# A change to a kernel

A Trainium2 kernel in raw Bass. Each change is traced through the code before it is run; then its result is given, and at the end why.

## The inputs

From the reference program:

~~~python
kernel_name = 'mk_macaron_d2_jaxref_r8_58c84e'
~~~

The reference program's inputs, by name, type and shape:

~~~text
L0_attn_x: float32 [32, 256, 128]
L0_attn_W_qkv: float32 [384, 128]
L0_attn_b_qkv: float32 [384]
L0_ffn_router_w: float32 [128, 8]
L0_ffn_w1: float32 [8, 128, 512]
L0_ffn_b1: float32 [8, 512]
L0_ffn_w2: float32 [8, 512, 128]
L0_ffn_b2: float32 [8, 128]
L0_ffn_gamma: float32 [8, 128]
L0_ffn_beta: float32 [8, 128]
L1_attn_w_q: float32 [128, 1024]
L1_attn_w_k: float32 [128, 1024]
L1_attn_w_v: float32 [128, 1024]
L1_attn_w_o: float32 [1024, 128]
L1_attn_rel_bias_table: float32 [32, 16]
L1_ffn_w_gate: float32 [352, 128]
L1_ffn_w_up: float32 [352, 128]
L1_ffn_w_down: float32 [128, 352]
~~~

## The kernel

This version passes the check below. Parts that the changes do not touch are left out, as marked.

~~~python
from contextlib import ExitStack
import numpy as np
import concourse.bass as bass
import concourse.mybir as mybir
F32 = mybir.dt.float32
F16 = mybir.dt.float16
I32 = mybir.dt.int32
U32 = mybir.dt.uint32
ALU = mybir.AluOpType
ACT = mybir.ActivationFunctionType
AX = mybir.AxisListType
P = 128
D = 128
SEQ = 256
BATCH = 32
TOKENS = BATCH * SEQ
TILES = TOKENS // P
GT = 4
GROUPS = TILES // GT
GN = GT * P
SEQ_TILES = SEQ // P
GROUP_SEQS = GN // SEQ
# ... lines 23 to 41 left out
    def sb(self, name, shape, dtype=F32):
        return self.stack.enter_context(self.nc.sbuf_tensor(self.prefix + name, shape, dtype))
    def ps(self, name, shape, dtype=F32):
        return self.stack.enter_context(self.nc.psum_tensor(self.prefix + name, shape, dtype))
    def sem(self, name):
        self.sems.append(self.stack.enter_context(self.nc.semaphore(self.prefix + name)))
        return self.sems[-1]
class Chain:
    def __init__(self, eng, sem):
        self.eng, self.sem, self.n = eng, sem, 0
# ... lines 52 to 71 left out
        self.rows, self.eps = rows, eps
# ... lines 73 to 79 left out
        for part in range(first_part, self.PARTS):
# ... lines 81 to 133 left out
        val = m.sb("val", [P, GT, D])
# ... lines 135 to 142 left out
        v_ps = m.ps("v_ps", [P, GT, D])
        s_ps = [m.ps(f"s_ps{b}", [P, 512]) for b in range(GROUP_SEQS)]
        o_ps = m.ps("o_ps", [P, GT, D])
        loaded = m.sem("loaded")
# ... lines 147 to 150 left out
        q_done, k_done, v_done = m.sem("q_done"), m.sem("k_done"), m.sem("v_done")
        q_ready, k_ready, v_ready = m.sem("q_ready"), m.sem("k_ready"), m.sem("v_ready")
        s_done, s_ready = m.sem("s_done"), m.sem("s_ready")
# ... lines 154 to 266 left out
            def outputs(i):
                pe.wait_ge(v_ready, i + 1)
                pe.wait_ge(o_free, i + 1)
                for b in range(GROUP_SEQS):
                    pe.wait_ge(s_ready, i * GROUP_SEQS + (b + 1))
                    t = b * SEQ_TILES
                    pe.matmul(o_ps[:, t, :], sT[:, b, 0:P], val[:, t, :], start=True, stop=True)
                    pe.matmul(o_ps[:, t + 1, :], sT[:, b, P:2 * P], val[:, t, :], start=True, stop=False)
                    ins = pe.matmul(o_ps[:, t + 1, :], sT[:, b, 2 * P:3 * P], val[:, t + 1, :], start=False, stop=True)
                ins.then_inc(o_done, 1)
# ... lines 277 to 288 left out
EXPERTS = 8
D_FF = 512
CHUNKS = D_FF // P
TOP_K = 2
# ... lines 293 to 295 left out
BLOCK_ROWS = BLOCK_TILES * P
REGION = TOKENS + BLOCK_ROWS
# ... lines 298 to 300 left out
SET = 2
SET_TILES = SET * BLOCK_TILES
SETS = -(-(TOKENS * TOP_K // BLOCK_ROWS + EXPERTS - 1) // (2 * SET)) * 2
# ... lines 304 to 308 left out
RING = 4
# ... lines 310 to 339 left out
        before = m.sb("before", [P, P], F16)
# ... lines 341 to 353 left out
        both = m.sb("both", [P, STEP, EXPERTS], F16)
# ... lines 355 to 375 left out
        loaded, link = m.sem("loaded"), m.sem("link")
# ... lines 377 to 385 left out
        def step_pairs(eng, pair, behind_first=None):
# ... lines 387 to 595 left out
        slot = [m.sb(f"slot{b}", [P, SET_TILES], U32) for b in range(RING)]
# ... lines 597 to 608 left out
        o_ps = [m.ps(f"o_ps{b}", [P, SET_TILES, D]) for b in range(2)]
        link, z_turned, high_ready, low_ready = m.sem("link"), m.sem("z_turned"), m.sem("high_ready"), m.sem("low_ready")
# ... lines 611 to 628 left out
        def early(n, first):
            return isinstance(n, int) and n < first
# ... lines 631 to 870 left out
class Combine:
    HALVES = 2
    HALF = GT // HALVES
    def __init__(self, x_res, routes, dram_results):
        self.x_res, self.gate = x_res, routes["gate"]
# ... lines 876 to 899 left out
    def weigh_second(self, act, i, first=0):
# ... lines 901 to 907 left out
    def add_first(self, v, i, first=0):
# ... lines 909 to 916 left out
    def add_second(self, eng, i, first=0):
# ... lines 918 to 923 left out
    def add(self, v, i, first=0):
# ... lines 925 to 944 left out
        self.scale = mem.sb(name + "_scale", [P, self.blocks])
# ... lines 946 to 977 left out
class Fp4Stream:
# ... lines 979 to 981 left out
        self.scale = mem.sb(name + "_scale", [P, self.blocks])
# ... lines 983 to 990 left out
        return v.tensor_reduce(self.peak, self.blocked(src), AX.X, ALU.max, apply_absolute_value=True)
# ... lines 992 to 999 left out
    def divide(self, eng, src, part=0, parts=1):
        at, size, blocks = self.width // parts * part, self.width // parts, self.blocks // parts
# ... lines 1002 to 1004 left out
    def size(self, act, sized, part=0, parts=1):
        at, size = self.width // parts * part, self.width // parts
        return act.activation(sized, self.ratio[:, at:at + size], ACT.Abs, scale=STEP_SCALE)
    def round_up(self, v, sized, part=0, parts=1):
        at, size = self.width // parts * part, self.width // parts
        return v.scalar_tensor_tensor(self.steps[:, at:at + size], sized, ROUND, self.ratio[:, at:at + size], ALU.max, ALU.add)
    def round_back(self, v, sized, part=0, parts=1):
        at, size = self.width // parts * part, self.width // parts
        steps = self.steps[:, at:at + size]
        return v.scalar_tensor_tensor(steps, sized, ROUND, steps, ALU.max, ALU.subtract, reverse1=True)
    def rescale(self, eng, out, part=0, parts=1):
        at, size, blocks = self.width // parts * part, self.width // parts, self.blocks // parts
        scale = self.scale[:, part * blocks:(part + 1) * blocks]
# ... lines 1018 to 1022 left out
        self.w_up_gate, self.w_down, self.ident, self.a = w_up_gate, w_down, ident, a
        self.rows = m.sb("rows", [P, self.HALVES + INNER])
        self.quant = Fp4(m, "w", self.HALVES + INNER)
        self.t_ps = [m.ps(f"w_ps{n}", [P, CHUNK_COUNT * P]) for n in range(3)]
        self.loaded, self.zeroed, self.quantised = m.sem("w_loaded"), m.sem("w_zeroed"), m.sem("w_quantised")
        self.turned, self.kept = m.sem("w_turned"), m.sem("w_kept")
# ... lines 1029 to 1050 left out
        for c, (at, size) in enumerate(INNER_CHUNKS):
# ... lines 1052 to 1063 left out
def fp4_ffn(nc, name, x_res, ident, w_up_gate, w_down, ln, raw_there, out_dram, attention):
    with ExitStack() as stack:
# ... lines 1066 to 1079 left out
        o_ps = m.ps("o_ps", [P, GT, D])
        size_ps = m.ps("size_ps", [P, PAIR, 512])
        HALVES = GT // PAIR
        HALF_W = PAIR * INNER
# ... lines 1084 to 1109 left out
        def _(v):
# ... lines 1111 to 1123 left out
            def hidden(i, half):
# ... lines 1125 to 1128 left out
                at = half * HALF_W
# ... lines 1130 to 1147 left out
            def add_output(i):
                v.wait_ge(o_done, i + 1)
                xg = x_res[:, bass.ds(i * GT, GT), :]
                v.scalar_tensor_tensor(xg, o_ps[:], 0.5, xg, ALU.mult, ALU.add).then_inc(o_free, 1)
# ... lines 1152 to 1239 left out
        def _(act):
# ... lines 1241 to 1311 left out
            last = GROUPS - 1
# ... lines 1313 to 1321 left out
        def _(pe):
# ... lines 1323 to 1368 left out
            def body(i):
                ahead, behind = there(i, 1), there(i, -1)
# ... lines 1371 to 1395 left out
            last = GROUPS - 1
# ... lines 1397 to 1401 left out
HEADS = 16
D_HEAD = 64
# ... lines 1404 to 1406 left out
QUAD = 4
QUADS = HEADS // QUAD
PROBS = 8
SCORES = 4
TURNS = 8
NEGS = 4
# ... lines 1413 to 1427 stand in the diff
BY_VECTOR, BY_POOL = range(2)
SPLIT_BY = (BY_VECTOR, BY_POOL, BY_VECTOR, BY_POOL, BY_VECTOR, BY_POOL, BY_VECTOR, BY_POOL)
DISTANCES = 2 * SEQ
class PositionBias:
    def __init__(self, nc, m, bias, a):
        self.bias, self.a = bias, a
        self.vec_dram = nc.dram_tensor("bias_by_distance", (HEADS, DISTANCES), F32, kind="Internal").ap()
# ... lines 1435 to 1439 left out
        self.loaded, self.picked, self.kept = m.sem("table_loaded"), m.sem("picked"), m.sem("vec_kept")
        self.written, self.skewed, self.bias_ready = m.sem("vec_written"), m.sem("skewed"), m.sem("bias_ready")
    def load(self, sp):
        sp.dma_start(self.table[:], self.a["bias_table"]).then_inc(self.loaded, 16)
        sp.dma_start(self.bucket_of[:], self.a["bucket_of"]).then_inc(self.loaded, 16)
# ... lines 1445 to 1447 left out
    def skew(self, sp):
        sp.wait_ge(self.written, 16)
        for t in range(SEQ_TILES):
            src = bass.AP(self.vec_dram.tensor, t * P, [[1, P], [DISTANCES, HEADS], [1, SEQ]])
            sp.dma_start(self.reversed[:, t, :, :], src).then_inc(self.skewed, 16)
    def pick(self, pe):
        pe.wait_ge(self.loaded, 32)
        pe.matmul(self.vec_ps[0:HEADS, :], self.table[:], self.bucket_of[:], start=True, stop=True).then_inc(self.picked, 1)
    def keep(self, act):
        act.wait_ge(self.picked, 1)
        act.activation(self.vec[:], self.vec_ps[0:HEADS, :], ACT.Copy).then_inc(self.kept, 1)
    def turn_round(self, act):
        act.wait_ge(self.skewed, 16 * SEQ_TILES)
        for t in range(SEQ_TILES):
            act.activation(self.bias[:, t, :, :], self.reversed[:, t, :, ::-1], ACT.Copy).then_inc(self.bias_ready, 1)
# ... lines 1463 to 1466 left out
def combine_and_prepare(nc, name, x_res, ident, bias, w_up_gate, w_down, norms, combine, a):
    with ExitStack() as stack:
        m = Memory(nc, stack, name)
        weights = Fp4Weights(m, w_up_gate, w_down, ident, a)
# ... lines 1471 to 1526 left out
class AttentionWeights:
    LOADS = 16 * 4
# ... lines 1529 to 1558 stand in the diff
        total = [m.sb(f"total{b}", [P, SEQ_TILES]) for b in range(PROBS)]
        inverse = [m.sb(f"inverse{b}", [P, SEQ_TILES]) for b in range(PROBS)]
# ... lines 1561 to 1571 stand in the diff
        s_done = [m.sem(f"s_done{h}") for h in range(2)]
        max_ready, part_high = m.sem("max_ready"), [m.sem(f"part_high{h}") for h in range(2)]
        part_low = [m.sem(f"part_low{h}") for h in range(2)]
# ... lines 1575 to 1633 stand in the diff
            return (i, k + n) if k + n < GROUP_UNITS else (i + 1, k + n - GROUP_UNITS)
        def unit_before(i, k, n):
# ... lines 1636 to 1643 stand in the diff
            per_round = SPLIT_BY.count(split_by(k))
            rounds = GROUP_UNITS // SPLIT_ROUND
            return i * (rounds * per_round) + (k // SPLIT_ROUND * per_round + SPLIT_BY[:k % SPLIT_ROUND + 1].count(split_by(k)))
        def turn_use(i, k):
            return i * (GROUP_UNITS // TURNS) + (k // TURNS + 1)
        def follows(i, g):
            return (i, g + 1) if g + 1 < QUADS else (i + 1, 0)
        def early(i, k, n):
# ... lines 1652 to 1677 stand in the diff
            def group(i):
                keep_keys(i)
                for k in range(GROUP_UNITS):
                    turn_parts(i, k)
            group(0)
            loop_groups(sp, 1, GROUPS, group)
        @block.vector
        def _(v):
            chain = Chain(v, link)
            def statistics_behind(i):
                v.wait_ge(o_added[1], i + 1)
                v.sem_inc(max_begun, 1)
# ... lines 1690 to 1696 stand in the diff
                for t in range(SEQ_TILES):
                    ins = v.tensor_tensor_reduce(neg[k % NEGS][:, t, :], s_ps[k % SCORES][:, t, :], bias[:, t, h, :], -1.0, HUGE,
                                                 ALU.add, ALU.min, neg_max[k % NEGS][:, t:t + 1])
                ins.then_inc(max_ready, 1)
            def invert(i, k):
                v.wait_ge(exp_ready, i * GROUP_UNITS + (k + 1))
                v.reciprocal(inverse[k % PROBS][:], total[k % PROBS][:]).then_inc(inverse_ready, 1)
            def low_part(i, k):
                v.wait_ge(part_high[BY_VECTOR], split_use(i, k))
                for t in range(SEQ_TILES):
# ... lines 1707 to 1717 stand in the diff
                    .then_inc(act_taken, 1)
            def take_queries(i, g, n):
# ... lines 1720 to 1742 stand in the diff
                    if k > 0 and split_by(k - 1) == BY_VECTOR:
# ... lines 1744 to 1759 stand in the diff
            norms.statistics(v, chain, None, first_part=1)
            v.scalar_tensor_tensor(shift[:], norms.mv[:, :, 0], -1.0, norms.rstd[:], ALU.mult, ALU.mult).then_inc(stats_ready, 1)
            for of in (Q, K):
# ... lines 1763 to 1776 stand in the diff
                body(i, False, True)
            body(GROUPS - 1, False, False)
            last = GROUPS - 1
            for b in range(GROUP_SEQS):
                add_output(last, b)
            statistics_behind(last)
        @block.scalar
        def _(act):
            def normalise(i):
                for r in range(GT):
                    t = bass.ds(i * GT + r, 1)
                    ins = act.activation(z[:, r:r + 1, :], x_res[:, t, :], ACT.Identity, bias=shift[:, t], scale=norms.rstd[:, t])
                ins.then_inc(z_ready, 1)
            def high_part(i, k):
                act.wait_ge(normalised, split_use(i, k))
                if not early(i, k, PROBS):
                    act.wait_ge(turned[k % TURNS], 16 * turn_use(i, k - PROBS))
                act.activation(parts[k % PROBS][:, HIGH, :, :], prob[k % PROBS][:], ACT.Copy).then_inc(part_high[BY_POOL], 1)
            def exponent(i, k):
                act.wait_ge(max_ready, i * GROUP_UNITS + (k + 1))
                if not early(i, k, PROBS):
                    act.wait_ge(part_low[split_by(k)], split_use(i, k) - SPLIT_BY.count(split_by(k)))
                for t in range(SEQ_TILES):
                    ins = act.activation(prob[k % PROBS][:, t, :], neg[k % NEGS][:, t, :], ACT.Exp, bias=neg_max[k % NEGS][:, t:t + 1],
                                         scale=-1.0, accum_out=total[k % PROBS][:, t:t + 1])
                ins.then_inc(exp_ready, 1)
# ... lines 1803 to 1831 stand in the diff
                        exponent(*unit_behind(i, k, 2))
# ... lines 1833 to 1856 stand in the diff
            for i in range(1, GROUPS - 1):
                body(i, False, True)
            body(GROUPS - 1, False, False)
            last = GROUPS - 1
# ... lines 1861 to 1868 stand in the diff
                pool.wait_ge(inverse_ready, i * GROUP_UNITS + (k + 1))
                if not early(i, k, PROBS):
                    pool.wait_ge(turned[k % TURNS], 16 * turn_use(i, k - PROBS))
                pool.sem_inc(taken, 1)
                pool.tensor_scalar(scaled_inverse[k % PROBS][:], inverse[k % PROBS][:], PROB_SCALE, None, ALU.mult)
                for t in range(SEQ_TILES):
# ... lines 1875 to 1877 left out
            def normalise(i, k):
                pool.wait_ge(inverse_ready, i * GROUP_UNITS + (k + 1))
# ... lines 1880 to 1888 left out
            def body(i, ahead):
                for k in range(1, GROUP_UNITS, 2):
# ... lines 1891 to 1894 left out
                    for n in (3, 2):
                        before = unit_before(i, k, n)
# ... lines 1897 to 1906 left out
        def _(pe):
            def turn_z(i):
                pe.wait_ge(z_ready, i + 1)
                if not first_group(i):
                    pe.wait_ge(act_taken, z_number(i) - 1)
                for r in range(GT):
                    ins = pe.transpose(act_ps[:, r * P:(r + 1) * P], z[:, r, :], ident[:])
                ins.then_inc(act_done, 1)
            def three_passes(out, lhsT, rhs, start=True, stop=True):
                pe.matmul(out, lhsT[0], rhs[0], start=start, stop=False)
                pe.matmul(out, lhsT[0], rhs[1], start=False, stop=False)
                return pe.matmul(out, lhsT[1], rhs[0], start=False, stop=stop)
            def project(out, g, use):
# ... lines 1920 to 1928 stand in the diff
                pe.wait_ge(act_taken, first_number(i, g, n) - 1)
                if g == 2 and n == 0:
                    pe.wait_ge(key_ready, i * 16 + 16)
                project(act_ps[:], g, FIRST_BANK[n]).then_inc(act_done, 1)
            def project_second(i, g, n):
                number = second_number(i, g, n)
                if not (isinstance(number, int) and number == 1):
# ... lines 1936 to 1943 stand in the diff
                if b == 0:
                    pe.wait_ge(act_taken, first_number(i, g, PAIR_SLOTS[pair]))
                    pe.wait_ge(v_taken, second_number(i, g, PAIR_SLOTS[pair]))
                if not early(i, k, SCORES):
                    pe.wait_ge(max_ready, i * GROUP_UNITS + (k + 2 - SCORES))
                toks = slice(b * SEQ, (b + 1) * SEQ)
                for t in range(SEQ_TILES):
                    rows = slice(b * SEQ + t * P, b * SEQ + (t + 1) * P)
                    for h in range(2):
                        half = slice(h * D_HEAD, (h + 1) * D_HEAD)
                        ins = pe.matmul(s_ps[(k + h) % SCORES][:, t, :], qkT[g % 2][half, Q, pair, rows], qkT[g % 2][half, K, pair, toks],
                                        start=True, stop=True)
# ... lines 1956 to 2022 stand in the diff
    def __init__(self, m, x_res, ident, x_dram, ident_dram):
        self.x_res, self.ident, self.x_dram, self.ident_dram = x_res, ident, x_dram, ident_dram
        self.ident_in = m.sem("ident_in")
        self.x_in = [m.sem(f"x_in{n}") for n in range(STREAM_PARTS)]
    def load_part(self, eng, n):
        per = TILES // STREAM_PARTS
        eng.dma_start(self.x_res[:, n * per:(n + 1) * per, :], self.x_dram[:, n * per:(n + 1) * per, :]).then_inc(self.x_in[n], 16)
    def load_ident(self, eng):
        eng.dma_start(self.ident[:], self.ident_dram).then_inc(self.ident_in, 16)
# ... lines 2032 to 2035 left out
def build(nc, a, out):
    x_dram = a["x"].rearrange("(t p) d -> p t d", p=P)
    out_dram = out.rearrange("(t p) d -> p t d", p=P)
    with ExitStack() as stack:
        m = Memory(nc, stack, "top_", clears=False)
        x_res = m.sb("x_res", [P, TILES, D])
        ident = m.sb("ident", [P, P])
# ... lines 2043 to 2088 left out
def layouts(w):
    def c(a):
        return np.ascontiguousarray(a)
    return {
# ... lines 2093 to 2098 left out
        "w2": c(w["L0_ffn_w2"].reshape(EXPERTS, CHUNKS, P, D).transpose(2, 0, 1, 3)),
# ... lines 2100 to 2102 left out
        "w_up": c(w["L1_ffn_w_up"]),
        "w_down": c(w["L1_ffn_w_down"]),
# ... lines 2105 to 2111 stand in the diff
def kernel(**inputs):
    import concourse.bacc as bacc
# ... lines 2114 to 2123 left out
~~~

## The check

Each version is built for the chip and then run in the instruction-level simulator with its race detector on. The run must end, and the outputs must be finite and agree with the reference within bounds. A version can fail by a data race, a semaphore race, a deadlock, NaN or inf, wrong values, a read of memory that it has not written, or a refusal by the build. The simulator fills memory that was never written with NaN and refuses most reads of bytes that still belong to an earlier tile. The race detector takes semaphore waits and drains, with what follows from them, as order. Queue order serves between TensorE's matmuls and transposes, except in the row-tile case below; on another engine it does not order a compute instruction's write after an earlier compute instruction's read, whatever the distance. It also counts as data races, when nothing orders them, two engines on one PSUM bank and 32-partition quadrant, reads included; two matmuls from different row tiles of one tiling mode into one bank and quadrant; and two Pool instructions in which different Q7 cores both read or both write the same 16 partitions, the cores being counted from each operand's start partition. A wait on an engine's compute instruction covers its earlier compute instructions. Most reads of SBUF or PSUM bytes last written under another tensor's name are refused, padding included.

## Change 1, to the kernel above

~~~diff
--- before.py
+++ after.py
@@ -1413,15 +1413,15 @@
 OUTPUT_LAG = 7
 Z_SCALE = 2.0 ** 8
 A_SCALE = 2.0 ** 4
-B_SCALE = 2.0 ** 4
 VALUE_SCALE = 2.0 ** 4
 PROB_SCALE = 2.0 ** 15
 QUAD_PAIRS = QUAD // 2
 Q, K, V = range(3)
-FIRST_BANK = ((Q, 0), (V, 0), (Q, 1), (V, 2))
-SECOND_BANK = ((K, 0), (V, 1), (K, 1), (V, 3))
 PAIR_SLOTS = (0, 2)
-VALUE_SLOTS = (1, 3)
+FIRST_VALUE, SECOND_VALUE = 1, 3
+FIRST_SLOTS, SECOND_SLOTS = (0, 1, 2), (0, 2, 3)
+FIRST_BANK = ((Q, 0), (V, 0), (Q, 1), None)
+SECOND_BANK = ((K, 0), None, (K, 1), (V, 1))
 UNITS = GROUP_SEQS * QUAD
 GROUP_UNITS = QUADS * UNITS
 SPLIT_ROUND = 8
@@ -1529,30 +1529,30 @@
     def __init__(self, m, a):
         self.a = a
         self.wqk = m.sb("wqk", [P, 2, HEADS // 2, D])
-        self.wvT = m.sb("wvT", [P, HEADS // 2, D])
+        self.wv = m.sb("wv", [P, HEADS * D_HEAD])
         self.wo = m.sb("wo", [P, HEADS // 2, D])
         self.loaded = m.sem("attention_loaded")
     def load(self, sp):
         sp.dma_start(self.wqk[:, Q], self.a["wq"]).then_inc(self.loaded, 16)
         sp.dma_start(self.wqk[:, K], self.a["wk"]).then_inc(self.loaded, 16)
-        sp.dma_start(self.wvT[:], self.a["wvT"]).then_inc(self.loaded, 16)
+        sp.dma_start(self.wv[:], self.a["wv"]).then_inc(self.loaded, 16)
         sp.dma_start(self.wo[:], self.a["wo"]).then_inc(self.loaded, 16)
     def wait(self, eng):
         eng.wait_ge(self.loaded, self.LOADS)
 def bias_attention(nc, name, x_res, ident, bias, norms, weights, raw_done):
     with ExitStack() as stack:
         m = Memory(nc, stack, name)
-        wqk, wvT, wo = weights.wqk, weights.wvT, weights.wo
+        wqk, wv, wo = weights.wqk, weights.wv, weights.wo
         wqk_high = m.sb("wqk_high", [P, 2, HEADS // 2, D], F16)
         wqk_low = m.sb("wqk_low", [P, 2, HEADS // 2, D], F16)
-        b_high = m.sb("b_high", [P, HEADS, D], F16)
-        b_low = m.sb("b_low", [P, HEADS, D], F16)
+        wv_high = m.sb("wv_high", [P, HEADS * D_HEAD], F16)
+        wv_low = m.sb("wv_low", [P, HEADS * D_HEAD], F16)
         z = m.sb("z", [P, GT, D])
         shift = m.sb("shift", [P, TILES])
         zT = m.sb("zT", [P, 2, GN], F16)
         keyT = m.sb("keyT", [P, 2, GN], F16)
         qkT = [m.sb(f"qkT{b}", [P, 2, QUAD_PAIRS, GN]) for b in range(2)]
-        val = [m.sb(f"val{b}", [P, 2, GT, QUAD * D], F16) for b in range(2)]
+        val = [m.sb(f"val{b}", [P, 2, GT, QUAD * D_HEAD], F16) for b in range(2)]
         neg = [m.sb(f"neg{b}", [P, SEQ_TILES, SEQ]) for b in range(NEGS)]
         neg_max = [m.sb(f"neg_max{b}", [P, SEQ_TILES]) for b in range(NEGS)]
         prob = [m.sb(f"prob{b}", [P, SEQ_TILES, SEQ]) for b in range(PROBS)]
@@ -1561,11 +1561,12 @@
         parts = [m.sb(f"parts{b}", [P, 2, SEQ_TILES, SEQ], F16) for b in range(PROBS)]
         probT = [m.sb(f"probT{b}", [P, 2, SEQ_TILES, SEQ_TILES, P], F16) for b in range(TURNS)]
         scaled_inverse = [m.sb(f"scaled_inverse{b}", [P, SEQ_TILES]) for b in range(PROBS)]
-        outT = [m.sb(f"outT{b}", [P, SEQ]) for b in range(GROUP_SEQS)]
+        ctxT = [m.sb(f"ctxT{b}", [P, SEQ]) for b in range(2)]
         s_ps = [m.ps(f"s_ps{b}", [P, SEQ_TILES, SEQ]) for b in range(SCORES)]
-        o_ps = [m.ps(f"o_ps{b}", [P, 2, SEQ]) for b in range(GROUP_SEQS)]
+        ctx_ps = m.ps("ctx_ps", [P, 2, SEQ])
+        o_ps = m.ps("o_ps", [P, GROUP_SEQS, SEQ_TILES, D])
         act_ps = m.ps("act_ps", [P, 512])
-        v_ps = m.ps("v_ps", [P, QUAD * D])
+        v_ps = m.ps("v_ps", [P, 512])
         link = m.sem("link")
         stats_ready, z_ready, act_done, act_taken = m.sem("stats_ready"), m.sem("z_ready"), m.sem("act_done"), m.sem("act_taken")
         v_done, v_high, v_taken = m.sem("v_done"), m.sem("v_high"), m.sem("v_taken")
@@ -1575,59 +1576,56 @@
         turned = [m.sem(f"turned{b}") for b in range(TURNS)]
         o_read, normalised, taken = m.sem("o_read"), m.sem("normalised"), m.sem("taken")
         exp_ready, inverse_ready = m.sem("exp_ready"), m.sem("inverse_ready")
-        o_kept, o_turned, o_added = ([m.sem(f"{key}{b}") for b in range(GROUP_SEQS)] for key in ("o_kept", "o_turned", "o_added"))
+        ctx_kept, mixed = m.sem("ctx_kept"), m.sem("mixed")
+        o_added = [m.sem(f"o_added{b}") for b in range(GROUP_SEQS)]
         qk_high, qk_low = m.sem("qk_high"), m.sem("qk_low")
-        b_done, b_high_kept, b_low_kept = m.sem("b_done"), m.sem("b_high_kept"), m.sem("b_low_kept")
+        wv_half, wv_ready = m.sem("wv_half"), m.sem("wv_ready")
         carried = m.sem("carried")
         high_ready, key_ready = m.sem("high_ready"), m.sem("key_ready")
         max_begun = m.sem("max_begun")
         block = stack.enter_context(nc.Block())
-        ACT_LEAD, ACT_USES = 1 + QUAD_PAIRS, QUADS * QUAD + 1
-        SECOND_LEAD, SECOND_USES = QUAD_PAIRS, QUADS * QUAD
-        QUAD_VALUES = len(VALUE_SLOTS)
-        Z_BEHIND, Z_UNIT = (2, 0), 2 * UNITS
+        PER_QUAD = len(FIRST_SLOTS)
+        FIRST_LEAD, FIRST_USES = 1 + QUAD_PAIRS, QUADS * PER_QUAD + 1
+        SECOND_LEAD, SECOND_USES = QUAD_PAIRS, QUADS * PER_QUAD
+        Z_QUAD, Z_UNIT = 2, 2 * UNITS + 5
+        VALUE_DOWN = VALUE_SCALE / (Z_SCALE * A_SCALE)
         OUT_SCALE = 1.0 / (PROB_SCALE * VALUE_SCALE)
         HIGH, LOW = range(2)
-        def value(g, part, n):
-            return val[g % 2][:, part, n, :]
+        SEQ_PAIRS = QUADS * QUAD_PAIRS
+        def value(g, part, seq):
+            return val[g % 2][:, part, seq * SEQ_TILES:(seq + 1) * SEQ_TILES, :].rearrange("p t d -> p (t d)")
         def last_group(i):
             return isinstance(i, int) and i == GROUPS - 1
         def first_group(i):
             return isinstance(i, int) and i == 0
         def unmade(i, g, n):
             return sum(slot <= n for slot in PAIR_SLOTS) if last_group(i) and g == QUADS - 1 else 0
-        def behind_z(i, g, n):
-            return 1 if (g, n) > Z_BEHIND and not last_group(i) else 0
+        def behind_z(i, g):
+            return 1 if g > Z_QUAD and not last_group(i) else 0
         def first_made(i, g, n):
-            return i * ACT_USES + (ACT_LEAD + g * QUAD + n + 1 + behind_z(i, g, n) - unmade(i, g, n))
+            return i * FIRST_USES + (FIRST_LEAD + g * PER_QUAD + FIRST_SLOTS.index(n) + 1 + behind_z(i, g) - unmade(i, g, n))
         def second_made(i, g, n):
-            return i * SECOND_USES + (SECOND_LEAD + g * QUAD + n + 1 - unmade(i, g, n))
+            return i * SECOND_USES + (SECOND_LEAD + g * PER_QUAD + SECOND_SLOTS.index(n) + 1 - unmade(i, g, n))
         def z_number(i):
-            return 1 if first_group(i) else (i - 1) * ACT_USES + (ACT_LEAD + Z_BEHIND[0] * QUAD + Z_BEHIND[1] + 2)
+            return 1 if first_group(i) else (i - 1) * FIRST_USES + (FIRST_LEAD + (Z_QUAD + 1) * PER_QUAD + 1)
         def first_number(i, g, n):
-            if n in VALUE_SLOTS:
+            if n == FIRST_VALUE:
                 return first_made(i, g, n)
             if g > 0:
                 return first_made(i, g - 1, n)
             return 2 + PAIR_SLOTS.index(n) if first_group(i) else first_made(i - 1, QUADS - 1, n)
         def second_number(i, g, n):
-            if n in VALUE_SLOTS:
+            if n == SECOND_VALUE:
                 return second_made(i, g, n)
             if g > 0:
                 return second_made(i, g - 1, n)
             return 1 + PAIR_SLOTS.index(n) if first_group(i) else second_made(i - 1, QUADS - 1, n)
-        def high_number(i, g, n):
-            return i * (QUADS * QUAD_VALUES + 1) + (1 + g * QUAD_VALUES + VALUE_SLOTS.index(n) + 1 + behind_z(i, g, n))
+        def high_number(i, g):
+            return i * (QUADS + 1) + (1 + g + 1 + behind_z(i, g))
         def high_z_number(i):
-            return 1 if first_group(i) else (i - 1) * (QUADS * QUAD_VALUES + 1) + (1 + Z_BEHIND[0] * QUAD_VALUES + 1)
-        def second_high_number(i, g, n):
-            return i * (QUADS * QUAD_VALUES) + (g * QUAD_VALUES + VALUE_SLOTS.index(n) + 1)
-        def a_heads(n):
-            first = n // 2 * 2 * QUAD + n % 2
-            return slice(first, n // 2 * 2 * QUAD + 2 * QUAD, 2)
-        FOLD_ORDER = (2, 3, 0, 1)
-        def a_bank(n):
-            return (*o_ps, *s_ps[2:])[n][:].rearrange("p t (h d) -> p (t h) d", d=D)
+            return 1 if first_group(i) else (i - 1) * (QUADS + 1) + (1 + Z_QUAD + 1 + 1)
+        def pair_number(i, k):
+            return i * (GROUP_UNITS // 2) + (k // 2 + 1)
         def quad_of(k):
             return k // UNITS
         def unit_behind(i, k, n):
@@ -1636,8 +1634,6 @@
             if k >= n:
                 return (i, k - n)
             return None if first_group(i) else (i - 1, k - n + GROUP_UNITS)
-        def pair_use(i, k):
-            return i * (GROUP_UNITS // 2) + (k // 2 + 1)
         def split_by(k):
             return SPLIT_BY[k % SPLIT_ROUND]
         def split_use(i, k):
@@ -1652,26 +1648,28 @@
             return isinstance(i, int) and i * GROUP_UNITS + k < n
         def projection(i, g, n):
             return (*(follows(i, g) if n in PAIR_SLOTS else (i, g)), n)
-        def has_slot(g, n, ahead):
-            return n in VALUE_SLOTS or g + 1 < QUADS or ahead
+        def has_slot(g, j, ahead):
+            if (SECOND_BANK if j % 2 else FIRST_BANK)[j // 2] is None:
+                return False
+            return j // 2 not in PAIR_SLOTS or g + 1 < QUADS or ahead
         def slot_at(i, k, ahead):
             if k < GROUP_UNITS:
-                return (i, quad_of(k), k % UNITS) if has_slot(quad_of(k), k % UNITS // 2, ahead) else None
+                return (i, quad_of(k), k % UNITS) if has_slot(quad_of(k), k % UNITS, ahead) else None
             return (i + 1, 0, 0) if ahead else None
         @block.sync
         def _(sp):
             def keep_keys(i):
                 if first_group(i):
-                    sp.wait_ge(s_done[0], pair_use(i, 0))
+                    sp.wait_ge(s_done[0], pair_number(i, 0))
                 else:
-                    sp.wait_ge(v_done, second_number(i - 1, QUADS - 1, VALUE_SLOTS[-1]))
+                    sp.wait_ge(v_done, second_number(i - 1, QUADS - 1, SECOND_VALUE))
                     sp.sem_inc(carried, 1)
                 sp.dma_start(keyT[:], zT[:]).then_inc(key_ready, 16)
             def turn_parts(i, k):
                 sp.wait_ge(part_low[split_by(k)], split_use(i, k))
                 sp.sem_inc(carried, 1)
                 if not early(i, k, TURNS):
-                    sp.wait_ge(o_read, i * GROUP_UNITS + (k - TURNS + 1))
+                    sp.wait_ge(o_read, i * (GROUP_UNITS // 2) + ((k - TURNS) // 2 + 1))
                     sp.sem_inc(carried, 1)
                 sp.dma_start_transpose(probT[k % TURNS][:].rearrange("p a t c q -> p (a t c) q"),
                                        parts[k % PROBS][:].rearrange("p a t n -> p (a t n)")).then_inc(turned[k % TURNS], 16)
@@ -1690,7 +1688,7 @@
                 norms.raw(v, i * GT, GT, x_res)
             def biased_max(i, k):
                 h = quad_of(k) * QUAD + k % QUAD
-                v.wait_ge(s_done[k % 2], pair_use(i, k))
+                v.wait_ge(s_done[k % 2], pair_number(i, k))
                 if not early(i, k, NEGS):
                     v.wait_ge(exp_ready, i * GROUP_UNITS + (k - NEGS + 1))
                 v.sem_inc(max_begun, 1)
@@ -1707,11 +1705,9 @@
                     ins = v.scalar_tensor_tensor(parts[k % PROBS][:, LOW, t, :], prob[k % PROBS][:, t, :],
                                                  scaled_inverse[k % PROBS][:, t:t + 1], parts[k % PROBS][:, HIGH, t, :], ALU.mult, ALU.subtract)
                 ins.then_inc(part_low[BY_VECTOR], 1)
-            def keep_low_second(i, g, n):
-                v.wait_ge(v_high, second_high_number(i, g, n))
-                tile = SECOND_BANK[n][1]
-                v.scalar_tensor_tensor(value(g, LOW, tile), v_ps[:], VALUE_SCALE / (Z_SCALE * B_SCALE), value(g, HIGH, tile),
-                                       ALU.mult, ALU.subtract).then_inc(v_taken, 1)
+            def keep_low_second(i, g):
+                v.wait_ge(v_high, i * QUADS + (g + 1))
+                v.scalar_tensor_tensor(value(g, LOW, 1), v_ps[:], VALUE_DOWN, value(g, HIGH, 1), ALU.mult, ALU.subtract).then_inc(v_taken, 1)
             def keep_low_z(i):
                 v.wait_ge(high_ready, high_z_number(i))
                 v.scalar_tensor_tensor(zT[:, 1, :], act_ps[:], Z_SCALE, zT[:, 0, :], ALU.mult, ALU.subtract)\
@@ -1720,23 +1716,24 @@
                 v.wait_ge(act_done, first_number(i, g, n))
                 v.tensor_scalar(qkT[g % 2][:, Q, FIRST_BANK[n][1], :], act_ps[:], 1.0 / (Z_SCALE * A_SCALE), None, ALU.mult)\
                     .then_inc(act_taken, 1)
-            def keep_low_first(i, g, n):
-                v.wait_ge(high_ready, high_number(i, g, n))
-                tile = FIRST_BANK[n][1]
-                v.scalar_tensor_tensor(value(g, LOW, tile), act_ps[:], VALUE_SCALE / (Z_SCALE * B_SCALE), value(g, HIGH, tile),
-                                       ALU.mult, ALU.subtract).then_inc(act_taken, 1)
+            def keep_low_first(i, g):
+                v.wait_ge(high_ready, high_number(i, g))
+                v.scalar_tensor_tensor(value(g, LOW, 0), act_ps[:], VALUE_DOWN, value(g, HIGH, 0), ALU.mult, ALU.subtract)\
+                    .then_inc(act_taken, 1)
             def add_output(i, b):
-                v.wait_ge(o_turned[b], i + 1)
+                v.wait_ge(mixed, pair_number(i, GROUP_UNITS - UNITS + (b + 1) * QUAD - 2))
                 xs = x_res[:, bass.ds(i * GT + b * SEQ_TILES, SEQ_TILES), :]
-                v.tensor_tensor(xs, o_ps[b][:, 1, :].rearrange("p (t d) -> p t d", d=D), xs, ALU.add).then_inc(o_added[b], 1)
+                v.tensor_tensor(xs, o_ps[:, b, :, :], xs, ALU.add).then_inc(o_added[b], 1)
             def body(i, first, ahead):
                 for k in range(GROUP_UNITS):
                     g, j = quad_of(k), k % UNITS
                     if k + 3 < GROUP_UNITS or ahead:
                         biased_max(*unit_behind(i, k, 3))
-                    if j // 2 in VALUE_SLOTS:
-                        (keep_low_second if j % 2 else keep_low_first)(i, g, j // 2)
-                    elif j % 2 == 0 and has_slot(g, j // 2, ahead):
+                    if j == 2 * FIRST_VALUE:
+                        keep_low_first(i, g)
+                    elif j == 2 * SECOND_VALUE + 1:
+                        keep_low_second(i, g)
+                    elif j % 2 == 0 and has_slot(g, j, ahead):
                         take_queries(*projection(i, g, j // 2))
                     if k == Z_UNIT + 1 and ahead:
                         keep_low_z(i + 1)
@@ -1744,16 +1741,12 @@
                         low_part(i, k - 1)
                     if k + 1 < GROUP_UNITS or ahead:
                         invert(*unit_behind(i, k, 1))
-                    if k == 5 and not first:
+                    if k == 4 and not first:
                         add_output(i - 1, 0)
+                    if k == 8 and not first:
+                        add_output(i - 1, 1)
                     if k == 9 and not first:
-                        add_output(i - 1, 1)
-                    if k == 10 and not first:
                         statistics_behind(i - 1)
-            def keep_low_b(n):
-                v.wait_ge(b_high_kept, FOLD_ORDER.index(n) + 1)
-                v.scalar_tensor_tensor(b_low[:, a_heads(n), :], a_bank(n), B_SCALE, b_high[:, a_heads(n), :], ALU.mult, ALU.subtract)\
-                    .then_inc(b_low_kept, 1)
             chain.restart()
             norms.raw(v, raw_done, TILES - raw_done, x_res)
             chain.link(v.memset(norms.tmp[:], 0.0))
@@ -1763,14 +1756,12 @@
                 v.wait_ge(qk_high, of + 1)
                 v.scalar_tensor_tensor(wqk_low[:, of], wqk[:, of], A_SCALE, wqk_high[:, of], ALU.mult, ALU.subtract).then_inc(qk_low, 1)
             keep_low_z(0)
-            for n in FOLD_ORDER[:2]:
-                keep_low_b(n)
             for n in PAIR_SLOTS:
                 take_queries(0, 0, n)
+            v.wait_ge(wv_half, 1)
+            v.scalar_tensor_tensor(wv_low[:], wv[:], A_SCALE, wv_high[:], ALU.mult, ALU.subtract).then_inc(wv_ready, 1)
             for k in range(3):
                 biased_max(0, k)
-            for n in FOLD_ORDER[2:]:
-                keep_low_b(n)
             invert(0, 0)
             body(0, True, True)
             for i in range(1, GROUPS - 1):
@@ -1803,29 +1794,32 @@
             def take_high_z(i):
                 act.wait_ge(act_done, z_number(i))
                 act.activation(zT[:, 0, :], act_ps[:], ACT.Copy, scale=Z_SCALE).then_inc(high_ready, 1)
-            def take_high_first(i, g, n):
-                act.wait_ge(act_done, first_number(i, g, n))
-                tile = FIRST_BANK[n][1]
-                act.activation(value(g, HIGH, tile), act_ps[:], ACT.Copy, scale=VALUE_SCALE / (Z_SCALE * B_SCALE)).then_inc(high_ready, 1)
-            def take_second(i, g, n):
+            def take_high_first(i, g):
+                act.wait_ge(act_done, first_number(i, g, FIRST_VALUE))
+                act.activation(value(g, HIGH, 0), act_ps[:], ACT.Copy, scale=VALUE_DOWN).then_inc(high_ready, 1)
+            def take_high_second(i, g):
+                act.wait_ge(v_done, second_number(i, g, SECOND_VALUE))
+                act.activation(value(g, HIGH, 1), v_ps[:], ACT.Copy, scale=VALUE_DOWN).then_inc(v_high, 1)
+            def take_keys(i, g, n):
                 act.wait_ge(v_done, second_number(i, g, n))
-                of, at = SECOND_BANK[n]
-                if of == V:
-                    act.activation(value(g, HIGH, at), v_ps[:], ACT.Copy, scale=VALUE_SCALE / (Z_SCALE * B_SCALE)).then_inc(v_high, 1)
-                else:
-                    act.activation(qkT[g % 2][:, of, at, :], v_ps[:], ACT.Copy, scale=1.0 / (Z_SCALE * A_SCALE)).then_inc(v_taken, 1)
-            def keep_output(i, b):
-                act.wait_ge(o_read, i * GROUP_UNITS + ((QUADS - 1) * UNITS + (b + 1) * QUAD))
-                if not first_group(i):
-                    act.wait_ge(o_turned[b], i)
-                act.activation(outT[b][:], o_ps[b][:, 0, :], ACT.Copy, scale=OUT_SCALE).then_inc(o_kept[b], 1)
+                act.activation(qkT[g % 2][:, K, SECOND_BANK[n][1], :], v_ps[:], ACT.Copy, scale=1.0 / (Z_SCALE * A_SCALE)).then_inc(v_taken, 1)
+            def keep_context(i, k):
+                act.wait_ge(o_read, pair_number(i, k))
+                if not early(i, k, 4):
+                    act.wait_ge(mixed, pair_number(i, k) - 2)
+                slot = k // 2 % 2
+                act.activation(ctxT[slot][:], ctx_ps[:, slot, :], ACT.Copy, scale=OUT_SCALE).then_inc(ctx_kept, 1)
             def body(i, first, ahead):
                 for k in range(GROUP_UNITS):
                     g, j = quad_of(k), k % UNITS
-                    if j % 2 and has_slot(g, j // 2, ahead):
-                        take_second(*projection(i, g, j // 2))
-                    if j % 2 == 0 and j // 2 in VALUE_SLOTS:
-                        take_high_first(i, g, j // 2)
+                    if j == 2 * FIRST_VALUE:
+                        take_high_first(i, g)
+                    elif j == 2 * SECOND_VALUE + 1:
+                        take_high_second(i, g)
+                    elif j % 2 and has_slot(g, j, ahead):
+                        take_keys(*projection(i, g, j // 2))
+                    if j % 2 == 0 and unit_before(i, k, 8):
+                        keep_context(*unit_before(i, k, 8))
                     if k == Z_UNIT + 1 and ahead:
                         take_high_z(i + 1)
                     if k + 2 < GROUP_UNITS or ahead:
@@ -1833,24 +1827,18 @@
                     before = unit_before(i, k, 2)
                     if before and split_by(before[1]) == BY_POOL:
                         high_part(*before)
-                    if k == 3 and not first:
-                        keep_output(i - 1, 0)
-                    if k == 7 and not first:
-                        keep_output(i - 1, 1)
                     if k == Z_UNIT - 5 and ahead:
                         normalise(i + 1)
             act.preload_act_table_set("exp_and_others")
             weights.wait(act)
             for of in (Q, K):
                 act.activation(wqk_high[:, of], wqk[:, of], ACT.Copy, scale=A_SCALE).then_inc(qk_high, 1)
-            for m_done, n in enumerate(FOLD_ORDER):
-                act.wait_ge(b_done, m_done + 1)
-                act.activation(b_high[:, a_heads(n), :], a_bank(n), ACT.Copy, scale=B_SCALE).then_inc(b_high_kept, 1)
             act.wait_ge(stats_ready, 1)
             normalise(0)
             take_high_z(0)
+            act.activation(wv_high[:], wv[:], ACT.Copy, scale=A_SCALE).then_inc(wv_half, 1)
             for n in PAIR_SLOTS:
-                take_second(0, 0, n)
+                take_keys(0, 0, n)
             exponent(0, 0)
             exponent(0, 1)
             body(0, True, True)
@@ -1861,8 +1849,8 @@
             for k in range(GROUP_UNITS - 2, GROUP_UNITS):
                 if split_by(k) == BY_POOL:
                     high_part(last, k)
-            for b in range(GROUP_SEQS):
-                keep_output(last, b)
+            for k in range(GROUP_UNITS - 8, GROUP_UNITS, 2):
+                keep_context(last, k)
         @block.gpsimd
         def _(pool):
             def high_part(i, k):
@@ -1920,9 +1908,12 @@
                 src = zT if g <= 1 else keyT
                 of, n = use
                 if of == V:
-                    toks, heads = slice(n * P, (n + 1) * P), slice(g * QUAD, (g + 1) * QUAD)
-                    return three_passes(out, (src[:, 0, toks], src[:, 1, toks]),
-                                        (b_high[:, heads, :].rearrange("p h d -> p (h d)"), b_low[:, heads, :].rearrange("p h d -> p (h d)")))
+                    wide = QUAD * D_HEAD
+                    cols = slice(g * wide, (g + 1) * wide)
+                    for t in range(SEQ_TILES):
+                        toks = slice((n * SEQ_TILES + t) * P, (n * SEQ_TILES + t + 1) * P)
+                        ins = three_passes(out[:, t * wide:(t + 1) * wide], (src[:, 0, toks], src[:, 1, toks]), (wv_high[:, cols], wv_low[:, cols]))
+                    return ins
                 pair = g * QUAD_PAIRS + n
                 return three_passes(out, (wqk_high[:, of, pair, :], wqk_low[:, of, pair, :]), (src[:, 0, :], src[:, 1, :]))
             def project_first(i, g, n):
@@ -1936,8 +1927,8 @@
                     pe.wait_ge(v_taken, number - 1)
                 project(v_ps[:], g, SECOND_BANK[n]).then_inc(v_done, 1)
             def project_slot(i, g, j):
-                if first_group(i) and g == 0 and j == 2 * VALUE_SLOTS[0]:
-                    pe.wait_ge(b_low_kept, QUADS)
+                if first_group(i) and g == 0 and j == 2 * FIRST_VALUE:
+                    pe.wait_ge(wv_ready, 1)
                 (project_second if j % 2 else project_first)(*projection(i, g, j // 2))
             def scores(i, k):
                 g, b, pair = quad_of(k), k % UNITS // QUAD, k % QUAD // 2
@@ -1956,67 +1947,64 @@
                         if t + 1 == SEQ_TILES:
                             ins.then_inc(s_done[h], 1)
             def outputs(i, k):
-                g, b, hd = quad_of(k), k % UNITS // QUAD, k % QUAD
-                first, last = g == 0 and hd == 0, g == QUADS - 1 and hd == QUAD - 1
-                if hd == 0:
-                    pe.wait_ge(act_taken, first_number(i, g, VALUE_SLOTS[b]))
-                    pe.wait_ge(v_taken, second_number(i, g, VALUE_SLOTS[b]))
-                if first and not first_group(i):
+                g, b, hd, slot = quad_of(k), k % UNITS // QUAD, k % QUAD, k // 2 % 2
+                if k % UNITS == 0:
+                    pe.wait_ge(act_taken, first_number(i, g, FIRST_VALUE))
+                if k % UNITS == QUAD:
+                    pe.wait_ge(v_taken, second_number(i, g, SECOND_VALUE))
+                if not early(i, k, 4):
+                    pe.wait_ge(ctx_kept, pair_number(i, k) - 2)
+                for h in range(2):
+                    pe.wait_ge(turned[(k + h) % TURNS], 16 * turn_use(i, k + h))
+                for c in range(SEQ_TILES):
+                    for of, by in ((HIGH, HIGH), (HIGH, LOW), (LOW, HIGH)):
+                        for h in range(2):
+                            cols = slice((hd + h) * D_HEAD, (hd + h + 1) * D_HEAD)
+                            ins = pe.matmul(ctx_ps[h * D_HEAD:(h + 1) * D_HEAD, slot, :].rearrange("p (t q) -> p t q", q=P),
+                                            val[g % 2][:, of, b * SEQ_TILES + c, cols], probT[(k + h) % TURNS][:, by, :, c, :],
+                                            start=c == 0 and of == by, stop=c == SEQ_TILES - 1 and of == LOW)
+                ins.then_inc(o_read, 1)
+            def mix(i, k):
+                b, pair, slot = k % UNITS // QUAD, quad_of(k) * QUAD_PAIRS + k % QUAD // 2, k // 2 % 2
+                pe.wait_ge(ctx_kept, pair_number(i, k))
+                if pair == 0 and not first_group(i):
                     pe.wait_ge(o_added[b], i)
-                pe.wait_ge(turned[k % TURNS], 16 * turn_use(i, k))
-                cols = slice(hd * D, (hd + 1) * D)
-                for c in range(SEQ_TILES):
-                    r = b * SEQ_TILES + c
-                    ins = three_passes(o_ps[b][:, 0, :].rearrange("p (t q) -> p t q", q=P), (val[g % 2][:, 0, r, cols], val[g % 2][:, 1, r, cols]),
-                                       (probT[k % TURNS][:, 0, :, c, :], probT[k % TURNS][:, 1, :, c, :]),
-                                       start=first and c == 0, stop=last and c == SEQ_TILES - 1)
-                ins.then_inc(o_read, 1)
-            def turn_output(i, b):
-                pe.wait_ge(o_kept[b], i + 1)
                 for t in range(SEQ_TILES):
-                    ins = pe.transpose(o_ps[b][:, 1, t * D:(t + 1) * D], outT[b][:, t * P:(t + 1) * P], ident[:])
-                ins.then_inc(o_turned[b], 1)
+                    ins = pe.matmul(o_ps[:, b, t, :], ctxT[slot][:, t * P:(t + 1) * P], wo[:, pair, :], start=pair == 0 and b == 0 and t == 0,
+                                    stop=pair == SEQ_PAIRS - 1, skip_group_check=True)
+                ins.then_inc(mixed, 1)
             def body(i, first, ahead):
                 for k in range(GROUP_UNITS):
                     g, j = quad_of(k), k % UNITS
                     if k % 2 == 0 and (k + SCORES < GROUP_UNITS or ahead):
                         scores(*unit_behind(i, k, SCORES))
-                    before = unit_before(i, k, OUTPUT_LAG)
-                    if before:
-                        outputs(*before)
+                    if k % 2:
+                        for stage, lag in ((outputs, OUTPUT_LAG), (mix, OUTPUT_LAG + 2)):
+                            before = unit_before(i, k, lag)
+                            if before:
+                                stage(*before)
                     slot = slot_at(i, k + 1, ahead)
                     if slot:
                         project_slot(*slot)
                     if k == Z_UNIT and ahead:
                         turn_z(i + 1)
-                    if k == 4 and not first:
-                        turn_output(i - 1, 0)
-                    if k == 8 and not first:
-                        turn_output(i - 1, 1)
             weights.wait(pe)
-            for n in FOLD_ORDER:
-                for j, h in enumerate(range(HEADS)[a_heads(n)]):
-                    rows = slice(h % 2 * D_HEAD, h % 2 * D_HEAD + D_HEAD)
-                    ins = pe.matmul(a_bank(n)[:, j, :], wvT[rows, h // 2, :], wo[rows, h // 2, :], start=True, stop=True)
-                ins.then_inc(b_done, 1)
             turn_z(0)
             pe.wait_ge(qk_low, 2)
             for n in PAIR_SLOTS:
                 project_first(0, 0, n)
                 project_second(0, 0, n)
             for k in range(0, SCORES, 2):
-                if k == 2:
-                    pe.wait_ge(b_low_kept, 2)
                 scores(0, k)
             project_slot(0, 0, 0)
             body(0, True, True)
             loop_groups(pe, 1, GROUPS - 1, lambda i: body(i, False, True))
             body(GROUPS - 1, False, False)
             last = GROUPS - 1
-            for k in range(GROUP_UNITS - OUTPUT_LAG, GROUP_UNITS):
+            for k in range(GROUP_UNITS - OUTPUT_LAG + 1, GROUP_UNITS, 2):
+                mix(last, k - 2)
                 outputs(last, k)
-            for b in range(GROUP_SEQS):
-                turn_output(last, b)
+            mix(last, GROUP_UNITS - 2)
 PHASES = ("M0", "A0", "M1", "C1", "F0", "A1", "F1")
 STREAM_PARTS = 4
 class Stream:
@@ -2105,7 +2093,7 @@
         "bias_table": c(w["L1_attn_rel_bias_table"]),
         "wq": c(w["L1_attn_w_q"].reshape(P, HEADS // 2, D)),
         "wk": c(w["L1_attn_w_k"].reshape(P, HEADS // 2, D)),
-        "wvT": c(w["L1_attn_w_v"].T.reshape(HEADS // 2, P, D).transpose(1, 0, 2)),
+        "wv": c(w["L1_attn_w_v"]),
         "wo": c(w["L1_attn_w_o"].reshape(HEADS // 2, P, D).transpose(1, 0, 2)),
         "bv": c(w["L0_attn_b_qkv"].reshape(3, D)[2]),
     }
~~~

### Trace

1. The hunks in order.
 - Constants: `B_SCALE` goes. `FIRST_BANK` and `SECOND_BANK` get a None each, and one value slot each (n=1 and n=3).
 - Weights: `wvT` becomes `wv` [P,1024]. `b_high/b_low` become `wv_high/wv_low`. `val` narrows to [P,2,4,256].
 - Buffers: `outT` becomes `ctxT` ×2. `o_ps` ×2 becomes one `ctx_ps` [P,2,256] and one `o_ps` [P,2,2,128].
 - Semaphores: `ctx_kept`, `mixed`, `wv_half`, `wv_ready` replace the o_kept, o_turned and b_* ones. The numbering helpers are rewritten.
 - sync: `o_read` is now counted per pair of units.
 - vector: one low value part per bank per quad, `add_output` waits on `mixed`, and its calls move to k=4 and k=8.
 - scalar: `keep_context` reads `ctx_ps` and writes `ctxT` at even k.
 - gpsimd: only context shown.
 - tensor: value projection per 128 tokens, `outputs` per head pair, new `mix`, a new order of stages in `body`, a new epilogue.
 - layouts: `wv` replaces `wvT`.

2. Does PSUM fit? s_ps is 4 × 2048 bytes (4 banks), ctx_ps is 2·256·4 = 2048 (1), o_ps is 2·2·128·4 = 2048 (1), and act_ps and v_ps are 1 each. The sum is 8 banks of 8. Both slots of `ctx_ps` lie in one bank, and both sequences of `o_ps` lie in one bank. SBUF shrinks: b_* was 2·4096 bytes against 2·2048 now, and val halves.

3. Do the first-bank numbers agree with issue order? `FIRST_USES` = 4·3+1 = 13. Uses are z=1, pair slots 2 and 3, slot 0 → 4, slot 2 → 5, slot 4 → 6, and so on to 12 after g=2. `Z_UNIT` = 21, and slot 22 is None, so z(1) is 13, as `z_number(1)` = 3+9+1 gives. g=3 gives 14, 15, 16, and group 1 slot 0 is 13+4 = 17. Consistent.

4. High counts: z=1, g=0..2 → 2, 3, 4, next z=5, g=3 → 6. `high_number(0,3)` = 1+3+1+1 = 6 and `high_z_number(1)` = 5. In the last group `behind_z` is 0 and `unmade` takes out the two skipped pair slots. Both agree with the calls.

5. Is `wv_low` written before use? Scalar writes `wv_high` and increments `wv_half`; vector waits on it, writes `wv_low`, increments `wv_ready`; tensor waits with `pe.wait_ge(wv_ready, 1)` at g=0, j=2, the first value slot. The second value slot is behind it on the same queue. Closed.

6. Accumulation flags in `outputs`. For c=0, `start=c == 0 and of == by` is true only for (HIGH,HIGH); LOW,LOW never occurs. h=0 writes partitions 0–63 and h=1 writes 64–127, so each start clears only its own two quadrants' bits in the bank. Slot 1's start also clears slot 0's bits, but slot 0's sum is already complete and data is kept. In `mix`, one start at pair 0, b=0, t=0 clears the bank; the other three regions then overwrite on their first write. Values are right.

7. Row tiles in `outputs`: `val[g % 2][:, ...]` contracts over all 128 partitions, so the two heads are column tiles in one row tile, in different quadrants. No same-engine conflict arises.

8. Deadlock? outputs(n) is at tensor unit n+7 and waits for keep_context(n-4), at scalar unit n+4. keep_context(n-4) needs mix(n-8), at tensor unit n+1. mix(n-2), at tensor unit n+7, needs keep_context(n-2), at scalar unit n+6, whose earlier waits reach tensor units before n+7. `add_output(i-1,0)` at k=4 needs mix(26) from k=3, and `add_output(i-1,1)` at k=8 needs mix(30) from k=7. No cycle.

9. Is scalar's read of `ctx_ps` kept apart from tensor's writes by bank? The Trainium skill's PSUM page says two engines must be kept apart by bank × quadrant, not by address, and that column-disjoint access still collides. Body order at odd k is `((outputs, OUTPUT_LAG), (mix, OUTPUT_LAG + 2))`. First trips: k=7 runs outputs(0,0) into slot 0, and k=9 runs outputs(0,2) into slot 1, then mix(0,0). Scalar's keep_context(0,0), at k=8, reads slot 0 after `o_read` ≥ 1.

10. What orders outputs(0,2) after that read? Its context wait is skipped by `early(i, k, 4)`. `mix(0,0)` waits `ctx_kept` ≥ 1, but stands after outputs(0,2). Other waits ahead of it:
 - scores(12) at k=8 needs max_ready ≥ 10, so biased_max(9), which needs exponent(5), scalar unit 3.
 - The slot-9 projection, issued at k=8, needs v_taken of slot 7, made by vector after scalar's `take_high_second` at unit 7. That precedes keep_context(0,0) at unit 8.
 - turned[2] and turned[3] rest on parts 2 and 3, whose scalar work is at units up to 5.
 None reaches scalar unit 8's read.

11. Does the steady state close it? For n=12, the wait is `ctx_kept` ≥ pair_number(n)-2, which is keep_context(8). The read of slot 1 by keep_context(10), at scalar unit 18, stays unordered with outputs(12) writing slot 0 of the same bank at tensor unit 19. The protection is by slot, while the conflict is by bank. The epilogue calls mix(last, k-2) before outputs(last, k), which does close it there, but the body has the opposite order.

12. The same question on `o_ps`. `add_output(i-1,0)`, vector k=4, waits on mixed through k=26 and reads the bank. Tensor at k=5 runs mix(i-1,28), whose waits are `ctx_kept` for 28 (scalar k=4), reaching vector no later than biased_max(5) at vector k=2, plus earlier projection waits. Nothing orders the write with the read. Later, mix(i,0) at k=9 waits only `o_added[0]`, while `add_output(i-1,1)` at vector k=8 reads the same bank. Two more unordered pairs.

13. Weighing. Numbering, flags, space and waits hold, so build and values give no earlier failure. The pair outputs(0,2) against keep_context(0,0) on `ctx_ps` is met first, in group 0, with no happens-before path in either direction; the `o_ps` pairs follow in group 1. The forecast is a data race through PSUM bank sharing.

Verdict before the run: it fails with a data race (chance of passing: 5 in 100).

### Result

The version failed with a data race.

~~~text
PsumBankConflict: PSUM bank conflict (core 0): PE WRITE(p5_ctx_ps) and the earlier Activation READ(p5_ctx_ps) both use PSUM bank 4, partitions 0-31, and nothing orders them: the earlier instruction is Activation instruction #1468 and engine PE is only synchronized with Activation instructions through #1464.
Prior Instruction I-28089 : ACT Activation wait:S[p5_o_read]>=1 out=[dt.float32@p5_ctxT0_set:[[256, 128], [1, 256]]] in=[dt.float32@p5_ctx_ps_set:[[512, 128], [1, 256]], 0, 0.0000019073486328125, 0] func=ActivationFunctionType.Copy  update:S[p5_ctx_kept]++1
Current Instruction I-33041 :  PE Matmult wait:S[p5_turned3]>=16 out=[dt.float32@p5_ctx_ps_set+256:[[512, 64], [1, 256]]] in=[dt.float16@p5_probT2_set:[[1024, 128], [256, 2], [1, 128]], dt.float16@p5_val0_set+128:[[2048, 128], [1, 64]]] start_tensor_calc=True stop_tensor_calc=False tile_size=(128, 64) tile_position=(0, 0) 
~~~

## Trying a fix

Steps 10 and 11 found this: PE's write at `p5_ctx_ps+256` is outputs(0,2) in slot 1, while Activation #1468 is keep_context(0,0) reading slot 0; PE's order reaches only #1464. Eight banks are full, so waits must cover the bank. Step 12's `o_ps` pairs need the same.

~~~diff
--- before.py
+++ after.py
@@ -1722,5 +1722,5 @@
                     .then_inc(act_taken, 1)
             def add_output(i, b):
-                v.wait_ge(mixed, pair_number(i, GROUP_UNITS - UNITS + (b + 1) * QUAD - 2))
+                v.wait_ge(mixed, pair_number(i, GROUP_UNITS - 2))
                 xs = x_res[:, bass.ds(i * GT + b * SEQ_TILES, SEQ_TILES), :]
                 v.tensor_tensor(xs, o_ps[:, b, :, :], xs, ALU.add).then_inc(o_added[b], 1)
@@ -1742,8 +1742,7 @@
                     if k + 1 < GROUP_UNITS or ahead:
                         invert(*unit_behind(i, k, 1))
-                    if k == 4 and not first:
-                        add_output(i - 1, 0)
                     if k == 8 and not first:
-                        add_output(i - 1, 1)
+                        for b in range(GROUP_SEQS):
+                            add_output(i - 1, b)
                     if k == 9 and not first:
                         statistics_behind(i - 1)
@@ -1953,6 +1952,6 @@
                 if k % UNITS == QUAD:
                     pe.wait_ge(v_taken, second_number(i, g, SECOND_VALUE))
-                if not early(i, k, 4):
-                    pe.wait_ge(ctx_kept, pair_number(i, k) - 2)
+                if not early(i, k, 2):
+                    pe.wait_ge(ctx_kept, pair_number(i, k) - 1)
                 for h in range(2):
                     pe.wait_ge(turned[(k + h) % TURNS], 16 * turn_use(i, k + h))
@@ -1969,5 +1968,6 @@
                 pe.wait_ge(ctx_kept, pair_number(i, k))
                 if pair == 0 and not first_group(i):
-                    pe.wait_ge(o_added[b], i)
+                    for n in range(GROUP_SEQS):
+                        pe.wait_ge(o_added[n], i)
                 for t in range(SEQ_TILES):
                     ins = pe.matmul(o_ps[:, b, t, :], ctxT[slot][:, t * P:(t + 1) * P], wo[:, pair, :], start=pair == 0 and b == 0 and t == 0,
~~~

Each outputs now follows the preceding keep_context, scalar unit k+6 before tensor unit k+7. Both output reads follow mix 30, at tensor unit 7, and precede the next group's mix 0, at unit 9. The new risk is a wait cycle, but vector unit 8 needs nothing from tensor unit 9. No buffer grows. Pool lines left out and values never yet compared leave some doubt; passing is likely. Chance of passing: 85 in 100.

The patched version passed the check.

The run confirms that the `ctx_ps` fault is gone. It does not test the `o_ps` edits alone, and the patched version was not run on a chip. The patch cures the fault by real order. It gives up writing one context slot while the other is copied, and adds sequence 0 at k=8 instead of k=4. Calling `mix` before `outputs` in tensor's `body`, as the epilogue does, is another place to mend `ctx_ps`.

## Why change 1 failed

The deciding rule is that no two engines may be on one bank and 32-partition quadrant unordered, whatever the columns. It is in the check and in the Trainium skill's PSUM page.

Before the change each sequence had its own bank in `o_ps`. Tensor's transposes into it waited for `o_kept[b]`, and the next group's sums for `o_added[b]`.

A chip would be harmed whenever the two overlap: the same page reports `PSUM_COLLISION` and wrong data in colliding reads. Whether they overlap on a chip is not run.

The trace in hindsight. The forecast was right. Steps 9 and 10 decided it, naming the very pair in the message. Step 10's chain ends at `take_high_second` in scalar unit 7, and the printed limit #1464 is likely that instruction: the two activations of `exponent(0,9)` and the one of `high_part(0,5)` follow it, and the next is read #1468.

Step 12 is false in one phrase, "waits only `o_added[0]`": `mix(i,0)` first waits `ctx_kept` at `pair_number(i, 0)`, which reaches scalar unit 8 and still not `add_output(i-1,1)`, so its finding stands.

The failing run stopped before the `o_ps` pairs of step 12 and the later trip of step 11, so it does not test them. The patched version orders both `o_ps` pairs: the two calls of `add_output` wait for the group's last pair, and `mix` waits for both `o_added` semaphores at pair 0.

To carry over. When separate PSUM buffers are merged into slots of one bank, check that, where the slots share a 32-partition quadrant, each engine's access to one slot is ordered with the other engine's access to the other slot. A wait placed after the write, or one that goes back two uses, does not by itself give that order.
